# A change to a kernel

A Trainium2 kernel in raw Bass. Each change is traced through the code before it is run; then its result is given, and at the end why.

## The inputs

From the reference program:

~~~python
kernel_name = 'mk_decoder_preln_d4_seqx_r8_1f1ff6'
~~~

The reference program's inputs, by name, type and shape:

~~~text
x: float32 [8, 256, 128]
ctx_1024: float32 [8, 512, 128]
mask_BxSxS2_ik1: int32 [8, 256, 512]
mask_SxS2_ik0: int32 [256, 512]
L0_attn_wq: float32 [128, 1024]
L0_attn_wk_down: float32 [128, 64]
L0_attn_wv_down: float32 [128, 64]
L0_attn_wk_up: float32 [32, 128]
L0_attn_wv_up: float32 [32, 128]
L0_attn_wo: float32 [1024, 128]
L0_xattn_w_q: float32 [128, 128]
L0_xattn_w_k: float32 [128, 128]
L0_xattn_w_v: float32 [128, 128]
L0_xattn_w_o: float32 [128, 128]
L0_ffn_gate_w: float32 [16, 128]
L0_ffn_w1: float32 [16, 128, 512]
L0_ffn_w2: float32 [16, 512, 128]
L1_attn_Wq: float32 [8, 128, 16]
L1_attn_bq: float32 [8, 16]
L1_attn_Wk: float32 [8, 128, 16]
L1_attn_bk: float32 [8, 16]
L1_attn_Wv: float32 [8, 128, 16]
L1_attn_bv: float32 [8, 16]
L1_attn_Wc2q: float32 [8, 16, 8]
L1_attn_bc2q: float32 [8, 8]
L1_attn_Wo: float32 [128, 128]
L1_attn_bo: float32 [128]
L1_attn_g1: float32 [128]
L1_attn_beta1: float32 [128]
L1_attn_g2: float32 [128]
L1_attn_beta2: float32 [128]
L1_attn_W1: float32 [128, 512]
L1_attn_b1: float32 [512]
L1_attn_Wm: float32 [512, 8]
L1_attn_bm: float32 [8]
L1_attn_Wqo: float32 [8, 512]
L1_attn_bqo: float32 [512]
L1_attn_W2: float32 [512, 128]
L1_attn_b2: float32 [128]
L1_xattn_Wq: float32 [128, 128]
L1_xattn_bq: float32 [128]
L1_xattn_Wk: float32 [128, 128]
L1_xattn_bk: float32 [128]
L1_xattn_Wv: float32 [128, 128]
L1_xattn_bv: float32 [128]
L1_xattn_Wo: float32 [128, 128]
L1_xattn_bo: float32 [128]
L1_ffn_gate_query: float32 [16, 128]
L1_ffn_log_temp: float32 []
L1_ffn_w1: float32 [16, 128, 512]
L1_ffn_b1: float32 [16, 512]
L1_ffn_w2: float32 [16, 512, 128]
L1_ffn_b2: float32 [16, 128]
L2_attn_Wq: float32 [128, 1024]
L2_attn_Wkv: float32 [128, 512]
L2_attn_Wo: float32 [1024, 128]
L2_attn_bo: float32 [128]
L2_xattn_Wq: float32 [128, 128]
L2_xattn_bq: float32 [128]
L2_xattn_Wk: float32 [128, 128]
L2_xattn_bk: float32 [128]
L2_xattn_Wv: float32 [128, 128]
L2_xattn_bv: float32 [128]
L2_ffn_gate_w: float32 [8, 128]
L2_ffn_expert_gate: float32 [8, 352, 128]
L2_ffn_expert_up: float32 [8, 352, 128]
L2_ffn_expert_down: float32 [8, 128, 352]
L2_ffn_shared_gate: float32 [352, 128]
L2_ffn_shared_up: float32 [352, 128]
L2_ffn_shared_down: float32 [128, 352]
L3_attn_Wa: float32 [3072, 128]
L3_attn_Wout_w: float32 [128, 1024]
L3_attn_Wout_b: float32 [128]
L3_xattn_Wq: float32 [128, 128]
L3_xattn_bq: float32 [128]
L3_xattn_Wk: float32 [128, 128]
L3_xattn_bk: float32 [128]
L3_xattn_Wv: float32 [128, 128]
L3_xattn_bv: float32 [128]
L3_xattn_Wo: float32 [128, 128]
L3_xattn_bo: float32 [128]
L3_ffn_router_w: float32 [32, 128]
L3_ffn_router_b: float32 [32]
L3_ffn_weights1: float32 [32, 128, 32]
L3_ffn_bias1: float32 [32, 32]
L3_ffn_weights2: float32 [32, 32, 128]
L3_ffn_bias2: float32 [32, 128]
~~~

## The kernel

This version passes the check below. Parts that the changes do not touch are left out, as marked.

~~~python
import concourse.bass as bass
from concourse import mybir
from concourse.alu_op_type import AluOpType as ALU
from contextlib import ExitStack
import struct
import numpy as np
F32 = mybir.dt.float32
BF16 = mybir.dt.bfloat16
I32 = mybir.dt.int32
U32 = mybir.dt.uint32
ACT = mybir.ActivationFunctionType
AX = mybir.AxisListType.X
P = 128
B = 8
S = 256
QT = S // P
NT = B * QT
KX = 512
EPS = 1e-5
# ... lines 20 to 26 stand in the diff
MASKED = -1e30
KEPT_A = 3968
KEPT_X = 1800
class Step:
    def __init__(self, sem, per_pass):
        self.sem, self.per_pass = sem, per_pass
# ... lines 33 to 38 left out
        self.sem, self.per_batch = sem, per_batch
def wait_tally(eng, tally, b, k):
    if b * tally.per_batch + k > 0:
        eng.wait_ge(tally.sem, b * tally.per_batch + k)
# ... lines 43 to 70 left out
        self.sem = ctx.enter_context(nc.semaphore(name + "_weights_ahead"))
# ... lines 72 to 87 left out
def plan_cross(a, cfg):
# ... lines 89 to 93 left out
    a.take("w_o", [1, P])
# ... lines 95 to 100 left out
def plan_rows(a, cfg):
    nkc, heads, kd = cfg["kchunks"], cfg["chunks"] * P // cfg["kd"], cfg["kd"]
    if cfg.get("latent"):
        a.take("q_turned", [heads, P])
        a.take("k_up", [kd])
        a.take("v_up", [kd])
        a.take("o_heads", [heads, P])
# ... lines 108 to 122 left out
def plan_fidelity(a, cfg):
# ... lines 124 to 132 left out
    a.take("w_o", [2, P])
    for n, shape in (("rows", [4, P]), ("w_1t", [4, P]), ("w_qot", [4, P]), ("w_2", [4, P]), ("b_2", [P])):
        a.take("tail_" + n, shape, loaded=False)
def attention_cross(nc, x_sb, const, w, cfg, ahead):
    H, HD, KT = 16, 8, KX // P
    qk_bias, out_bias, masked = cfg.get("qk_bias"), cfg.get("out_bias"), cfg.get("masked")
    scale = cfg["scale"]
    GH = 4
    GROUPS = H // GH
    HALF = H // 2
    T_BANKS, S_SLOTS = 3, 2
# ... lines 144 to 163 stand in the diff
        both.append(("t", (u, 0), off))
        both += places.get((s, 1), [])
        both.append(("t", (u, 1), off))
# ... lines 167 to 175 stand in the diff
    with ExitStack() as ctx:
        sb = lambda n, s, d=F32: ctx.enter_context(nc.sbuf_tensor(cfg["name"] + n, s, d))
        ps = lambda n, s, d=F32: ctx.enter_context(nc.psum_tensor(cfg["name"] + n, s, d))
        sem = Semaphores(nc, ctx, cfg["name"])
        w_q, w_k, w_v, w_o = (ahead.tiles[n] for n in ("w_q", "w_k", "w_v", "w_o"))
# ... lines 181 to 193 left out
        xn = sb("xn", [P, QT, P])
        xT = sb("xT", [P, S])
        whole = {"q": sb("q_whole", [P, S]), "k": sb("k_whole", [P, KX])}
        rest = {"q": sb("q_rest", [P, S]), "k": sb("k_rest", [P, KX])}
# ... lines 198 to 204 stand in the diff
        v = sb("v", [P, 2, KT, H, 32])
        mx = sb("mx", [P, QT, H])
        mrest = sb("mrest", [P, QT, H])
        mparts = sb("mparts", [P, QT, 8, H], BF16)
        m_rows = sb("m_rows", [P, 2, S], BF16)
# ... lines 210 to 213 left out
        headsT = sb("headsT", [P, S])
        ps_s = ps("ps_s", [P, S_SLOTS, 2, BANK])
        ps_t = ps("ps_t", [P, T_BANKS, BANK])
        ps_o = ps("ps_o", [P, 2, S])
        tally = lambda n, per_batch: Tally(sem(n), per_batch)
        cleared, filled, two_made = sem("cleared"), sem("filled"), sem("two_made")
        mask_loaded, mask_made = sem("mask_loaded"), sem("mask_made")
# ... lines 221 to 237 stand in the diff
            wait_tally(eng, full[o[0]], o[2], place_in(o[0], o[1]) + 1)
        def wait_out(eng, o):
            wait_tally(eng, out[o[0]], o[2], place_in(o[0], o[1]) + 1)
        def t_bank(o):
            return ps_t[:, t_place[o] % T_BANKS, :]
        def s_bank(o):
            return ps_s[:, s_place[o] % S_SLOTS]
        def outputs(g):
            return ps_o[:, g % 2, :]
        def split(eng, name, steps, b):
# ... lines 248 to 256 left out
        with nc.Block() as block:
            @block.sync
            def _(sp):
# ... lines 260 to 264 left out
                for kind, k, b in order:
                    par = b % 2
                    if kind == "ln" and b >= 2:
                        wait_out(sp, ("v", 0, b - 2))
                        sp.dma_start(sources[:, par, :], w["ctxT"][b]).then_inc(src_loaded.sem, 16)
                    if kind == "split":
                        wait_tally(sp, q_split, b, 4)
                        sp.dma_start(q_dram[0:3].rearrange("i p k -> p i k"), parts["q"][:]).then_inc(q_stored.sem, 16)
                        sp.dma_start(q_dram[3:5].rearrange("i p k -> p i k"), parts["q"][:, 0:2, :]).then_inc(q_stored.sem, 16)
                        wait_tally(sp, k_split, b, 4)
                        sp.dma_start(k_dram[:].rearrange("i p k -> p i k"), parts["k"][:]).then_inc(k_stored.sem, 16)
# ... lines 276 to 284 stand in the diff
                            wait_tally(sp, full["t"], b - 2, 2 * QUARTER * (k + 1))
                        elif k == 0:
                            sp.wait_ge(filled, 2 * (b + 1))
                        wait_tally(sp, q_stored, b, 32)
                        for a in range(3):
                            sp.dma_start(q_stack[24 * a:24 * a + 24, par, heads],
                                         q_dram[a:a + 3].rearrange("i (d h) k -> (i d) h k", h=H)[:, heads]
                                         ).then_inc(stacked[k].sem, 16)
                        wait_tally(sp, k_stored, b, 16)
                        for a in range(3):
                            sp.dma_start(k_stack[24 * a:24 * a + 24, par, heads],
                                         k_dram[:].rearrange("i (d h) k -> (i d) h k", h=H)[:, heads]
                                         ).then_inc(stacked[k].sem, 16)
            @block.gpsimd
            def _(pool):
                pool.memset(two_ones[:], ONE_PAIR).then_inc(two_made, 1)
                pool.memset(mparts[:], 0.0).then_inc(cleared, 1)
                for kind, k, b in order:
                    if kind == "ln":
# ... lines 304 to 309 left out
                    if kind == "x" and out_bias:
                        wait_tally(pool, ln_done, b + 1, 0)
                        rows = x_sb[:, b * QT:(b + 1) * QT, :]
                        pool.tensor_tensor(rows, rows, b_o[:].rearrange("p (a k) -> p a k", a=1).broadcast_to([P, QT, P]),
                                           ALU.add).then_inc(biased.sem, 1)
                    if kind == "split":
                        for quarter in stacked:
                            wait_tally(pool, quarter, b, 0)
                        if b > 0:
                            wait_out(pool, ("q", 0, b))
                            split(pool, "q", q_split, b)
                        wait_out(pool, ("k", 0, b))
                        split(pool, "k", k_split, b)
            @block.vector
            def _(dve):
                for o in order:
                    kind, k, b = o
                    par = b % 2
                    if kind == "ln":
# ... lines 329 to 336 left out
                    if kind == "ln_rest":
                        wait_tally(dve, ln_pool, b, 1)
                        wait_tally(dve, full["x"], b, 0)
# ... lines 340 to 342 left out
                    if kind == "split" and b == 0:
                        wait_out(dve, ("q", 0, b))
                        split(dve, "q", q_split, b)
# ... lines 346 to 353 left out
                    if kind == "s":
# ... lines 355 to 357 left out
                        if masked:
                            for t in range(QT):
                                span = s_bank(o)[:, t, :]
                                last = dve.tensor_tensor_reduce(span, span, mask_q[:, t, :], 1.0, 2 * MASKED, ALU.add, ALU.max,
                                                                accum_out=mx[:, t, k:k + 1])
                        else:
                            last = dve.tensor_reduce(mx[:, :, k], s_bank(o), AX, ALU.max)
                        last.then_inc(out["s"].sem, 1)
                    if kind == "negate":
                        hs = slice(HALF * k, HALF * (k + 1))
                        wait_tally(dve, out["s"], b, HALF * (k + 1))
                        if k == 0:
                            wait_tally(dve, full["m"], b, 0)
                        else:
                            wait_tally(dve, full["m"], b, 1)
                        dve.tensor_scalar(mparts[:, :, 0, hs], mx[:, :, hs], -1.0, None, ALU.mult).then_inc(m_steps.sem, 1)
                        wait_tally(dve, m_steps, b, 4 * k + 1)
                        dve.scalar_tensor_tensor(mparts[:, :, 1, hs], mx[:, :, hs], -1.0, mparts[:, :, 0, hs], ALU.mult,
                                                 ALU.subtract).then_inc(m_steps.sem, 1)
                        dve.scalar_tensor_tensor(mrest[:, :, hs], mx[:, :, hs], -1.0, mparts[:, :, 0, hs], ALU.mult,
# ... lines 378 to 387 stand in the diff
                            wait_tally(dve, pv_done, b - 1, 0)
                        for t in range(KT):
                            last = dve.tensor_tensor(v[:, par, t, :, 0:HD],
                                                     s_bank(o)[:, 0, t * P:(t + 1) * P].rearrange("p (h d) -> p h d", h=H),
                                                     b_v[:].rearrange("p (h d) -> p h d", h=H), ALU.add)
                        last.then_inc(out["v"].sem, 1)
                    if kind == "norm":
                        wait_full(dve, o)
                        blocks = s_bank(o).rearrange("p t (h c) -> p t h c", c=32)
                        dve.reciprocal(inverse[:], blocks[:, :, :, HD]).then_inc(inverted.sem, 1)
                        wait_tally(dve, inverted, b, 1)
                        wait_tally(dve, full["turned"], b, 0)
                        for t in range(QT):
                            last = dve.tensor_tensor(heads_out[:, t], blocks[:, t, :, 0:HD],
# ... lines 402 to 413 stand in the diff
                    lower = slice(P // 2, P)
                    for stack, words in ((q_stack, const["zero"]), (k_stack, two_ones)):
                        dst = stack[lower, par].rearrange("p h k -> p (h k)").bitcast(F32)
                        act.activation(dst, words[lower, 0:1].broadcast_to(list(dst.shape)), ACT.Copy).then_inc(filled, 1)
                act.wait_ge(two_made, 1)
                fill_stacks(0)
                for o in order:
                    kind, k, b = o
                    par = b % 2
                    if kind == "split" and b == 0:
                        fill_stacks(1)
                    if kind == "x":
                        wait_full(act, o)
                        act.activation(xT[:], t_bank(o)[:, 0:S], ACT.Copy).then_inc(out["x"].sem, 1)
                    if kind == "q":
# ... lines 429 to 432 left out
                        if qk_bias:
                            act.activation(whole["q"][:], t_bank(o)[:, 0:S], ACT.Identity, bias=b_q[:]).then_inc(out["q"].sem, 1)
                        else:
                            act.activation(whole["q"][:], t_bank(o)[:, 0:S], ACT.Copy).then_inc(out["q"].sem, 1)
                    if kind == "k":
                        wait_full(act, o)
                        wait_tally(act, k_split, b, 0)
                        if qk_bias:
                            act.activation(whole["k"][:], t_bank(o), ACT.Identity, bias=b_k[:]).then_inc(out["k"].sem, 1)
                        else:
                            act.activation(whole["k"][:], t_bank(o), ACT.Copy).then_inc(out["k"].sem, 1)
                    if kind == "v" and not qk_bias:
# ... lines 445 to 449 left out
                        act.activation(v[:, par, :, :, 0:HD], s_bank(o)[:, 0, :].rearrange("p (t h d) -> p t h d", t=KT, h=H),
                                       ACT.Copy).then_inc(out["v"].sem, 1)
                    if kind == "t":
                        u, j = k
                        wait_full(act, o)
                        read = H * b + u - RING
# ... lines 456 to 461 stand in the diff
                            wait_tally(act, full["norm"], b, 0)
# ... lines 463 to 469 stand in the diff
                for o in order:
                    kind, k, b = o
                    par = b % 2
                    if o in t_place and t_place[o] >= T_BANKS:
                        wait_out(pe, t_users[t_place[o] - T_BANKS])
                    if o in s_place and s_place[o] >= S_SLOTS:
                        wait_out(pe, s_users[s_place[o] - S_SLOTS])
                    if kind == "x":
                        if b == 0:
                            keep_clock(pe, const, t_bank(o), 10)
                        wait_tally(pe, ln_done, b + 1, 0)
                        for t in range(QT):
                            last = pe.transpose(t_bank(o)[:, t * P:(t + 1) * P], xn[:, t, :], const["ident"][:])
                        last.then_inc(full["x"].sem, 1)
                    if kind == "q":
# ... lines 485 to 487 left out
                        pe.matmul(t_bank(o)[:, 0:S], w_q, xT[:], start=True, stop=True).then_inc(full["q"].sem, 1)
                    if kind == "k":
                        if b >= 2:
                            wait_tally(pe, src_loaded, b - 2, 16)
                        pe.matmul(t_bank(o), w_k, sources[:, par, :], start=True, stop=True).then_inc(full["k"].sem, 1)
                    if kind == "v":
                        for t in range(KT):
                            last = pe.matmul(s_bank(o)[:, 0, t * P:(t + 1) * P], sources[:, par, t * P:(t + 1) * P], w_v, start=True, stop=True)
                        last.then_inc(full["v"].sem, 1)
                    if kind == "s":
                        if b == 0 and k == 0:
                            pe.wait_ge(cleared, 2)
                            keep_clock(pe, const, s_bank(o)[:, 0, :], 24)
                        if k % QUARTER == 0:
                            wait_tally(pe, stacked[k // QUARTER], b, 6 * 16)
                        for t in range(QT):
                            last = pe.matmul(s_bank(o)[:, t, :], q_stack[0:MAX_ROW, par, k, t * P:(t + 1) * P], k_stack[0:MAX_ROW, par, k, :],
                                             start=True, stop=True)
                        last.then_inc(full["s"].sem, 1)
# ... lines 507 to 513 stand in the diff
                        u, j = k
# ... lines 515 to 521 stand in the diff
                            if masked:
                                last = pe.matmul(dst, const["ident_bf"][:], mask_k[:, kt, :], start=False, stop=True)
                        last.then_inc(full["t"].sem, 1)
                    if kind in ("values_first", "values_second"):
                        if kind == "values_first":
# ... lines 527 to 534 stand in the diff
                                h = GH * k + j
                                last = pe.matmul(outputs(k)[32 * j:32 * j + 32, :], v[:, par, t, h, :], p_ring[:, h % RING, t * S:(t + 1) * S],
                                                 start=(t == 0), stop=(t == KT - 1), skip_group_check=True)
                        if kind == "values_second":
                            last.then_inc(pv_done.sem, 1)
                    if kind == "norm":
                        wait_tally(pe, o_done, b, GROUPS)
                        for t in range(QT):
                            for g in range(GROUPS):
                                last = pe.transpose(s_bank(o)[:, t, g * P:(g + 1) * P], oT[:, g, t * P:(t + 1) * P], const["ident"][:])
                        last.then_inc(full["norm"].sem, 1)
                    if kind == "turned":
                        wait_out(pe, ("norm", 0, b))
                        for t in range(QT):
# ... lines 549 to 561 stand in the diff
    R = P // kd
    RS = cfg.get("group", R)
    GROUPS = R // RS
    U = C * GROUPS
    causal, rope, latent, out_bias = cfg.get("causal"), cfg.get("rope"), cfg.get("latent"), cfg.get("out_bias")
# ... lines 567 to 569 left out
    G = B * C
# ... lines 571 to 577 left out
    order = []
    def put(kind, b, k=0):
        if 0 <= b < B:
            order.append((kind, b, k))
    if latent:
        order.append(("absorb", 0, 0))
    for u in range(-2 * U, B * U + 2 * U + 1):
        b, part = divmod(u, U)
        first, second = cfg["slots"][part]
        ends = lambda i: i % GROUPS == GROUPS - 1
        put("scores", b, part)
        put("max", b, part)
        for kind, k, off in first:
            put(kind, b + off, k)
# ... lines 592 to 596 left out
        if ends(u - 1):
            put("inverse", *divmod((u - 1) // GROUPS, C))
        for kind, k, off in second:
            put(kind, b + off, k)
        if ends(u - 2):
            for kind in ("spread", "values", "outputs"):
                put(kind, *divmod((u - 2) // GROUPS, C))
    consumer = {"x": "act", "spread": "act", "y": "dve", "q": cfg["q_to"], "k": cfg["k_to"], "v": cfg["v_to"]}
    items = [o for o in order if o[0] in consumer]
# ... lines 606 to 616 left out
    with ExitStack() as ctx:
        sb = lambda n, s, d=F32: ctx.enter_context(nc.sbuf_tensor(name + n, s, d))
        ps = lambda n, s, d=F32: ctx.enter_context(nc.psum_tensor(name + n, s, d))
        sem = Semaphores(nc, ctx, name)
# ... lines 621 to 623 left out
        w_o = sb("w_o", [P, C, P])
# ... lines 625 to 659 left out
        inverted, widened = sem("inverted"), sem("widened")
        turn_full = sem("turn_full")
        copied = {"act": sem("act_copied"), "dve": sem("dve_copied")}
        pv_full, o_done, x_done = sem("pv_full"), sem("o_done"), sem("x_done")
# ... lines 664 to 693 left out
        with nc.Block() as block:
            @block.sync
            def _(sp):
                if ahead.own:
                    ahead.load(sp)
                if not latent:
                    sp.dma_start(w_o[:], w["w_o"]).then_inc(w_o_in, 16)
# ... lines 701 to 703 left out
            def _(pool):
                if out_bias:
                    ahead.loaded(pool)
                for o in order:
                    kind, b, k = o
                    if kind == "ln":
# ... lines 710 to 716 left out
                    if kind == "inverse":
                        g = b * C + k
                        pool.wait_ge(inverted, g + 1)
# ... lines 720 to 731 left out
            def _(dve):
                if rope:
                    ahead.loaded(dve)
                for o in order:
                    kind, b, k = o
                    g = b * C + k
                    if kind == "absorb":
                        dve.wait_ge(absorbed, 2)
                        dve.tensor_copy(w_o[:].rearrange("p c k -> p (c k)"), ps_s[:, 1, 0:C * P]).then_inc(absorb_out, 1)
                    if kind == "ln":
# ... lines 742 to 749 left out
                    if kind == "ln_rest":
# ... lines 751 to 791 left out
                    if kind == "inverse":
                        dve.wait_ge(exp_done, (g + 1) * R)
                        dve.reciprocal(inverse[:, g % SUM_RING], sums[:, g % SUM_RING]).then_inc(inverted, 1)
                    if kind == "outputs":
                        dve.wait_ge(pv_full, g + 1)
                        wait_taken(dve, ("spread", b, k))
                        dve.tensor_tensor(oT[:, b % 2, k, :], ps_o[:, 0:S], spread[:, g % 2, :], ALU.mult).then_inc(o_done, 1)
# ... lines 799 to 805 left out
            def _(act):
                for o in order:
                    kind, b, k = o
                    g = b * C + k
                    if kind == "absorb":
                        act.wait_ge(absorbed, 1)
                        act.activation(w_q[:], ps_s[:, 0, 0:C * P], ACT.Copy, scale=-cfg["scale"]).then_inc(absorb_out, 1)
                    if kind == "x":
                        wait_item(act, o)
                        act.activation(xT[:], item_bank(o)[:, 0:S], ACT.Copy).then_inc(took["act"], 1)
                    if kind in ("q", "k", "v") and consumer[kind] == "act":
                        dst, src, took_it = projected(act, o)
                        act.activation(dst, src, ACT.Copy, scale=cfg["q_scale"] if kind == "q" else 1.0).then_inc(took_it, 1)
# ... lines 819 to 828 left out
                    if kind == "turn":
                        for n, c, j, slot in heads_of(b, k):
                            if copy_engine(n) == "act":
# ... lines 832 to 834 left out
                                act.activation(probsT[:, n % T_RING, 0:used], ps_p[:, n % 2, 0:used], ACT.Copy).then_inc(copied["act"], 1)
                    if kind == "spread":
                        wait_item(act, o)
                        if g >= 2:
                            act.wait_ge(o_done, g - 1)
                        act.activation(spread[:, g % 2, :], item_bank(o)[:, 0:S], ACT.Copy).then_inc(took["act"], 1)
            @block.tensor
            def _(pe):
                ahead.loaded(pe)
                for o in order:
# ... lines 845 to 880 left out
                    if kind == "scores":
# ... lines 882 to 892 left out
                        for t in range(QT):
                            for n, c, j, slot in heads_of(b, k):
                                rows = slice(kd * j, kd * (j + 1))
                                last = pe.matmul(ps_s[:, n % s_banks, S * t:S * t + keys_of(t)], qT[rows, par, c, t * P:(t + 1) * P],
# ... lines 897 to 913 left out
                    if kind == "values":
# ... lines 915 to 918 left out
                        if g >= 1:
                            pe.wait_ge(o_done, g)
# ... lines 921 to 927 left out
                    if kind == "y":
                        pe.wait_ge(o_done, (b + 1) * C)
# ... lines 930 to 935 left out
def attention_masked(nc, x_sb, const, w, name, ahead):
# ... lines 937 to 941 left out
    order = []
    def put(kind, b, k=0):
        if 0 <= b < B:
            order.append((kind, b, k))
# ... lines 946 to 963 left out
    with ExitStack() as ctx:
        sb = lambda n, s, d=F32: ctx.enter_context(nc.sbuf_tensor(name + n, s, d))
        ps = lambda n, s, d=F32: ctx.enter_context(nc.psum_tensor(name + n, s, d))
        sem = Semaphores(nc, ctx, name)
# ... lines 968 to 990 left out
        copied, inverted, pv_full, x_done = sem("copied"), sem("inverted"), sem("pv_full"), sem("x_done")
# ... lines 992 to 997 left out
        with nc.Block() as block:
# ... lines 999 to 1023 left out
            def _(dve):
                for o in order:
# ... lines 1026 to 1060 left out
                    if kind == "values":
                        dve.wait_ge(exp_done, u + 1)
                        dve.reciprocal(inverse[:, par, k:k + 1], sums[:, par, k:k + 1]).then_inc(inverted, 1)
                        dve.wait_ge(pv_full, u + 1)
                        dve.wait_ge(inverted, u + 1)
                        rows = x_sb[:, b * QT + k, :]
# ... lines 1067 to 1069 left out
            def _(act):
                for o in order:
                    kind, b, k = o
                    u, par = b * QT + k, b % 2
                    if kind == "x":
                        wait_item(act, o)
                        act.activation(xT[:], ps_m[:, 0:S], ACT.Copy).then_inc(took["act"], 1)
# ... lines 1077 to 1094 left out
                    if kind == "turn":
# ... lines 1096 to 1098 left out
                        act.activation(probsT[:, u % 3, :], ps_p[:, u % 2, :], ACT.Copy).then_inc(copied, 1)
# ... lines 1100 to 1153 left out
    for _ in range(times):
        pe.matmul(bank, const["ones_bf"][:], wide, start=True, stop=True)
def normalize_all(nc, x_sb, xn, xT, const, name, to_dram=(), stored=None, loads=()):
    with ExitStack() as ctx:
        sb = lambda n, s, d=F32: ctx.enter_context(nc.sbuf_tensor(name + n, s, d))
        sem = Semaphores(nc, ctx, name)
# ... lines 1160 to 1165 left out
        turned, copied = sem("turned"), sem("copied")
        with nc.Block() as block:
# ... lines 1168 to 1191 left out
            def _(act):
                for c in range(4 if xT is not None else 0):
                    act.wait_ge(turned, 4 * (c + 1))
                    act.activation(xT[:, c * BANK:(c + 1) * BANK], ps_x[:, c, :], ACT.Copy).then_inc(copied, 1)
# ... lines 1196 to 1205 left out
def ffn_argmax_experts(nc, x_sb, const, w, cfg):
# ... lines 1207 to 1211 left out
    LN_PART, H_RING, LAG = NT // 2, 4, 2
    HALF = NT // 2
    BARRED = 1e30
    with ExitStack() as ctx:
        sb = lambda n, s, d=F32: ctx.enter_context(nc.sbuf_tensor(cfg["name"] + n, s, d))
        sem = Semaphores(nc, ctx, cfg["name"])
# ... lines 1218 to 1241 left out
        y_out, t_full, x_done, stored = sem("y_out"), sem("t_full"), sem("x_done"), sem("stored")
# ... lines 1243 to 1247 left out
        t_bank = ps[:, 7, :]
        logit_bank = lambda half: ps[:, 4 + 2 * half, 0:HALF * E].rearrange("p (t e) -> p t e", t=HALF)
        with nc.Block() as block:
# ... lines 1251 to 1270 left out
            def _(dve):
# ... lines 1272 to 1316 left out
                for blk in range(NB):
                    dve.wait_ge(t_full, blk + 1)
                    tiles = slice(blk * TB, (blk + 1) * TB)
                    dve.tensor_tensor(x_sb[:, tiles, :], x_sb[:, tiles, :], t_bank.rearrange("p (t d) -> p t d", t=TB), ALU.add).then_inc(
                        x_done, 1)
            @block.scalar
            def _(act):
                for c in range(NB):
                    act.wait_ge(x_turned, TB * (c + 1))
                    act.activation(xT[:, c * BANK:(c + 1) * BANK], ps[:, c, :], ACT.Copy).then_inc(x_copied, 1)
                def chosen(blk):
                    act.wait_ge(oh_full, blk + 1)
                    act.activation(ohT[:, blk * BANK:(blk + 1) * BANK], oh_bank(blk), ACT.Copy).then_inc(oh_out, 1)
# ... lines 1330 to 1332 left out
                for m in range(N):
# ... lines 1334 to 1341 left out
                    if done >= 0 and m - LAG - 2 == done * CH + CH - 1:
# ... lines 1343 to 1345 left out
                        act.activation(yT[:, done % 2, :], y_bank(done), ACT.Relu).then_inc(y_out, 1)
                act.wait_ge(h_read, N)
                act.wait_ge(t_full, NB - 2)
                act.activation(yT[:, (NB - 1) % 2, :], y_bank(NB - 1), ACT.Relu).then_inc(y_out, 1)
            @block.tensor
            def _(pe):
# ... lines 1352 to 1356 left out
                def turn_choice(blk):
                    pe.wait_ge(route, ROUTE * (blk * TB // HALF + 1))
# ... lines 1359 to 1372 left out
                def down(m):
                    blk, c = divmod(m, CH)
                    if c == 0:
                        if blk >= 2:
                            pe.wait_ge(y_out, blk - 1)
# ... lines 1378 to 1381 left out
                def turn_back(blk):
                    pe.wait_ge(y_out, blk + 1)
# ... lines 1384 to 1418 left out
def ffn_routed_experts(nc, x_sb, const, w, cfg, follow):
# ... lines 1420 to 1422 left out
    TILE = 2 * P
# ... lines 1424 to 1428 left out
    W_RING, Y_RING, H_RING, LN_PART, PART, LOAD_PART = 4, 4, 4, NT // 2, 4, 6
    LOADS = -(-SPARE // LOAD_PART)
    tables = const["tile_tables"]
    with ExitStack() as ctx:
        sb = lambda n, s, d=F32: ctx.enter_context(nc.sbuf_tensor(cfg["name"] + n, s, d))
        sem = Semaphores(nc, ctx, cfg["name"])
# ... lines 1435 to 1475 left out
        h_full, gate_out, h_out, y_full, y_out = (sem(n) for n in ("h_full", "gate_out", "h_out", "y_full", "y_out"))
# ... lines 1477 to 1485 left out
        t_bank = lambda n: ps[:, 4 + n % 2, 0:TILE]
        y_bank = lambda n: ps[:, 6 + n % 2, 0:2 * P]
        with nc.Block() as block:
# ... lines 1489 to 1511 left out
            def _(pool):
# ... lines 1513 to 1534 left out
                for s in range(SPARE):
                    pool.wait_ge(homes, 3 * (s // LOAD_PART + 1))
                    pool.wait_ge(y_out, FIRST + s + 1)
# ... lines 1538 to 1541 left out
                    if s + W_RING < SPARE:
                        pool.wait_ge(y_full, FIRST + s + 1)
                        fetch_weights(s + W_RING)
            @block.vector
            def _(dve):
# ... lines 1547 to 1627 left out
                def products(n):
                    for i, (c0, rows) in enumerate(parts):
                        m = HC * n + i
                        dve.wait_ge(gate_out, m + 1)
                        if i == 0 and n >= 2:
                            dve.wait_ge(y_full, n - 1)
                        dve.tensor_tensor(hid[0:rows, n % 2, i, :], gated[0:rows, m % H_RING, :], h_bank(m)[0:rows, TILE:2 * TILE],
                                          ALU.mult).then_inc(h_out, 1)
                def result(n):
                    dve.wait_ge(y_full, n + 1)
                    full = y_bank(n).rearrange("p (a d) -> p a d", a=2)
                    if n < FIRST:
                        dve.tensor_tensor(x_sb[:, 2 * n:2 * n + 2, :], x_sb[:, 2 * n:2 * n + 2, :], full, ALU.add).then_inc(y_out, 1)
# ... lines 1641 to 1644 left out
                    dve.tensor_copy(y[:, s % Y_RING], full).then_inc(y_out, 1)
# ... lines 1646 to 1662 left out
                dve.wait_ge(y_out, FIRST)
# ... lines 1664 to 1672 left out
            def _(act):
                for c in range(NT // 4):
                    act.wait_ge(x_turned, 4 * (c + 1))
                    act.activation(xT[:, c * BANK:(c + 1) * BANK], ps[:, c, :], ACT.Copy).then_inc(x_copied, 1)
                act.wait_ge(route, 2)
                act.activation(prob[:], logits[:], ACT.Exp).then_inc(exped, 1)
                for c in range(NT // 4):
                    part = slice(4 * c, 4 * c + 4)
                    act.activation(xn[:, 1, part, 0:P], xn[:, 0, part, 0:P], ACT.Copy).then_inc(doubled, 1)
                def gates(n):
                    for i, (c0, rows) in enumerate(parts):
# ... lines 1684 to 1687 left out
                        act.activation(gated[0:rows, m % H_RING, :], h_bank(m)[0:rows, 0:TILE], ACT.Silu).then_inc(gate_out, 1)
                def turned_copy(n):
# ... lines 1690 to 1692 left out
                    act.activation(slotsT[:, n % 2, :], t_bank(n), ACT.Copy).then_inc(rows_out, 1)
# ... lines 1694 to 1701 left out
            def _(pe):
# ... lines 1703 to 1744 left out
                def down(n):
                    wt = weights_of(n)
                    pe.wait_ge(h_out, HC * (n + 1))
                    if n >= 2:
                        pe.wait_ge(y_out, n - 1)
# ... lines 1750 to 1753 left out
                    last.then_inc(y_full, 1)
# ... lines 1755 to 1778 left out
def ffn_capacity_experts(nc, x_sb, const, w, cfg, follow):
    E, HID = 16, 512
    CAP = int(1.25 * NT * P / E)
    HC = HID // P
    PLACES = E * CAP
    HALF = CAP // 2
    PART, Y_RING, LN_PART = 4, 4, NT // 2
    PT = PLACES // P
    with ExitStack() as ctx:
        sb = lambda n, s, d=F32: ctx.enter_context(nc.sbuf_tensor(cfg["name"] + n, s, d))
        sem = Semaphores(nc, ctx, cfg["name"])
# ... lines 1790 to 1822 left out
        h_full, h_out, y_full, y_out = sem("h_full"), sem("h_out"), sem("y_full"), sem("y_out")
# ... lines 1824 to 1828 left out
        t_bank = lambda e: ps[:, 1 + e % 2, 0:CAP]
        h_bank = lambda e, k: ps[:, 4 + 2 * (e % 2) + k, 0:2 * CAP]
        y_bank = lambda e: ps[0:HALF, 3 * (e % 2), 0:2 * P]
        with nc.Block() as block:
# ... lines 1833 to 1851 left out
            def _(pool):
# ... lines 1853 to 1864 left out
                for e in range(E):
                    pool.wait_ge(homes, 3 * (e // PART + 1))
                    pool.wait_ge(y_out, e + 1)
# ... lines 1868 to 1872 left out
            def _(dve):
# ... lines 1874 to 1924 left out
                def turned_copy(e):
# ... lines 1926 to 1928 left out
                    dve.tensor_copy(slotsT[:, e % 2, :], t_bank(e)).then_inc(rows_out, 1)
# ... lines 1930 to 1940 left out
                for e in range(E):
# ... lines 1942 to 1945 left out
                    dve.wait_ge(y_full, e + 1)
                    if e >= Y_RING:
                        dve.wait_ge(y_stored[e % Y_RING], 32 * (e // Y_RING))
                    dve.tensor_copy(y[:, e % Y_RING], y_bank(e).rearrange("p (a d) -> p a d", a=2)).then_inc(y_out, 1)
# ... lines 1950 to 1955 left out
            def _(act):
                for c in range(NT // 4):
                    act.wait_ge(x_turned, 4 * (c + 1))
                    act.activation(xT[:, c * BANK:(c + 1) * BANK], ps[:, 4 + c, :], ACT.Copy).then_inc(x_copied, 1)
# ... lines 1960 to 1962 left out
                for n in range(E // PART):
                    act.dma_start(slots[:, 2 * PART * n:2 * PART * (n + 1), :],
                                  slot_dram[n * PART * CAP:(n + 1) * PART * CAP].rearrange("(t p) d -> p t d", p=HALF)).then_inc(
                                      slots_in[n], 16)
                for e in range(E):
                    if e >= 2:
                        act.wait_ge(y_full, e - 1)
# ... lines 1970 to 1974 left out
            def _(pe):
# ... lines 1976 to 2017 left out
                def back_to_model(e):
                    pe.wait_ge(h_out, 2 * e + 2)
                    if e >= 2:
                        pe.wait_ge(y_out, e - 1)
# ... lines 2022 to 2036 left out
def ffn_choosing_experts(nc, x_sb, const, w, cfg, follow):
    E, HID, CAP, ROUNDS = 16, 512, int(S * 2.0 / 16), 6
# ... lines 2039 to 2041 left out
    J = B // BQ
    ROWS = J * P
    with ExitStack() as ctx:
        sb = lambda n, s, d=F32: ctx.enter_context(nc.sbuf_tensor(cfg["name"] + n, s, d))
        sem = Semaphores(nc, ctx, cfg["name"])
# ... lines 2047 to 2074 left out
        rows = sb("rows", [P, E * J, P])
# ... lines 2076 to 2089 left out
        h_full, h_out, y_full, y_out = sem("h_full"), sem("h_out"), sem("y_full"), sem("y_out")
        even_back, odd_back, summed = sem("even_back"), sem("odd_back"), sem("summed")
        t_bank = lambda e: ps[:, 1 + e % 2, 0:ROWS]
# ... lines 2093 to 2286 left out
def attention_fidelity(nc, x_sb, y_all, const, w, name, tail_loads, tail_loaded, ahead, follow):
    H, HD, NQ = 8, 16, 8
    PAIRS, GROUPS, RING3 = H // 2, 2, 3
    HALF, TILT, SIN_PART, EPS_COS = 0.5, 0.1, 10.0, 1e-8
# ... lines 2291 to 2298 left out
    order = []
    def put(kind, b, k=0):
        if 0 <= b < B:
            order.append((kind, b, k))
# ... lines 2303 to 2361 left out
    with ExitStack() as ctx:
        sb = lambda n, s, d=F32: ctx.enter_context(nc.sbuf_tensor(name + n, s, d))
        ps = lambda n, s, d=F32: ctx.enter_context(nc.psum_tensor(name + n, s, d))
        sem = Semaphores(nc, ctx, name)
        w_q, w_k, w_v, w_c, w_o = (ahead.tiles[n] for n in ("w_q", "w_k", "w_v", "w_c", "w_o"))
# ... lines 2367 to 2408 left out
        inverted, widened, pv_full, o_done, y_out = sem("inverted"), sem("widened"), sem("pv_full"), sem("o_done"), sem("y_out")
# ... lines 2410 to 2426 left out
        with nc.Block() as block:
# ... lines 2428 to 2503 left out
            def _(dve):
# ... lines 2505 to 2507 left out
                for o in order:
# ... lines 2509 to 2554 left out
                    if kind == "fid":
# ... lines 2556 to 2559 left out
                        for a in range(2):
# ... lines 2561 to 2564 left out
                            for t in range(QT):
                                split = lambda ap: ap.rearrange("p (t k) -> p t k", t=QT)
# ... lines 2567 to 2606 left out
                    if kind == "y":
                        wait_item(dve, o)
                        dve.wait_ge(based, b + 1)
                        rows = y_all[:, b * QT:(b + 1) * QT, :]
# ... lines 2611 to 2667 left out
            def _(pe):
# ... lines 2669 to 2671 left out
                for o in order:
# ... lines 2673 to 2732 left out
                    if kind in ("cw", "dots"):
# ... lines 2734 to 2739 left out
                        for t in range(QT):
                            for a in range(2):
                                j = 2 * (k % 2) + a
                                rows = slice(32 * j, 32 * j + 32)
# ... lines 2744 to 2788 left out
    sem = Semaphores(nc, ctx, name)
# ... lines 2790 to 2796 left out
def fidelity_tail(nc, x_sb, y_all, const, t, name):
# ... lines 2798 to 2801 left out
    with ExitStack() as ctx:
        sb = lambda n, s: ctx.enter_context(nc.sbuf_tensor(name + n, s, F32))
        ps = lambda n, s: ctx.enter_context(nc.psum_tensor(name + n, s, F32))
        sem = t["semaphores"]
# ... lines 2806 to 2824 left out
        with nc.Block() as block:
# ... lines 2826 to 2832 left out
                pool.wait_ge(t["sem"], LOADED)
# ... lines 2834 to 2913 left out
                act.wait_ge(t["sem"], LOADED)
# ... lines 2915 to 2929 left out
            def _(pe):
                pe.wait_ge(t["sem"], LOADED)
# ... lines 2932 to 2961 left out
                for i in range(NB):
                    for a in range(TB):
                        rows = slice(32 * a, 32 * a + 32)
# ... lines 2965 to 2967 left out
def attention_fidelity_layer(nc, x_sb, const, w, cfg, ahead, follow):
    name = cfg["name"]
    with ExitStack() as ctx:
        y_all = ctx.enter_context(nc.sbuf_tensor(name + "y_all", [P, NT, P], F32))
# ... lines 2972 to 2978 left out
        sem = Semaphores(nc, own, "start_")
# ... lines 2980 to 2996 left out
def decoder(nc, x, out, const_in, layers):
    experts = {"L0f": ffn_capacity_experts, "L1f": ffn_choosing_experts, "L2f": ffn_routed_experts, "L3f": ffn_argmax_experts}
    with ExitStack() as ctx:
        x_sb = ctx.enter_context(nc.sbuf_tensor("x_sb", [P, NT, P], F32))
# ... lines 3001 to 3037 left out
        with nc.semaphore("stored") as stored, nc.Block() as block:
# ... lines 3039 to 3092 left out
def layouts(I):
# ... lines 3094 to 3109 left out
    order=[h for p in pairs for h in p]
# ... lines 3111 to 3166 left out
ROWS={
# ... lines 3168 to 3179 left out
def kernel(**inputs):
# ... lines 3181 to 3184 left out
    def dram(name, a):
        arrays[name] = np.ascontiguousarray(a)
        return nc.dram_tensor(name, arrays[name].shape, mybir.dt.from_np(arrays[name].dtype), kind="ExternalInput").ap()
# ... lines 3188 to 3199 left out
~~~

## The check

Each version is built for the chip and then run in the instruction-level simulator with its race detector on. The run must end, and the outputs must be finite and agree with the reference within bounds. A version can fail by a data race, a semaphore race, a deadlock, NaN or inf, wrong values, a read of memory that it has not written, or a refusal by the build. The simulator fills memory that was never written with NaN and refuses most reads of bytes that still belong to an earlier tile.

## Change 1, to the kernel above

~~~diff
--- before.py
+++ after.py
@@ -20,7 +20,7 @@
 QUARTER = 4
 MAX_ROW = P - 3
 ONE_PAIR = struct.unpack("<f", struct.pack("<I", 0x3f803f80))[0]
-LAG = 12
+LAG = 13
 RING = 8
 BANK = 512
 MASKED_FINITE = -1e9
@@ -144,20 +144,19 @@
     places = {}
     def put(kind, k, time, phase):
         places.setdefault((time % H, phase), []).append((kind, k, 1 - time // H))
-    for kind, k, time, phase in (("ln", 0, -15, 1), ("ln_rest", 0, -15, 3), ("x", 0, -14, 3), ("q", 0, -12, 2), ("k", 0, -11, 2),
-                                 ("split", 0, -11, 3), ("stack", 0, -5, 3), ("stack", 1, -4, 3), ("stack", 2, -3, 3),
-                                 ("stack", 3, -2, 3), ("v", 0, 3, 3), ("negate", 0, 7, 3), ("m", 0, 9, 3),
+    for kind, k, time, phase in (("ln", 0, -19, 1), ("ln_rest", 0, -18, 1), ("x", 0, -16, 3), ("q", 0, -14, 2), ("k", 0, -13, 2),
+                                 ("split", 0, -13, 3), ("stack", 0, -7, 3), ("stack", 1, -6, 3), ("stack", 2, -5, 3),
+                                 ("stack", 3, -3, 3), ("v", 0, 3, 3), ("negate", 0, 7, 3), ("m", 0, 9, 3),
                                  ("negate", 1, 15, 3), ("m", 1, 17, 3)):
         put(kind, k, time, phase)
     for g in range(GROUPS):
         ends = LAG + GH * g + GH - 1
-        put("values_first", g, ends + (1 if g == 2 else 2), 3)
-        put("values_second", g, ends + (2 if g == 2 else 3), 2)
-        put("outputs", g, ends + (3 if g == 2 else 4), 1)
+        put("values_first", g, ends + 2, 3)
+        put("values_second", g, ends + 3, 2)
+        put("outputs", g, ends + 4, 1)
     put("norm", 0, LAG + 22, 2)
-    put("turned", 0, LAG + 24, 2)
-    put("project", 0, LAG + 25, 2)
-    put("add", 0, LAG + 25, 3)
+    put("turned", 0, LAG + 25, 1)
+    put("y", 0, LAG + 26, 2)
     both = []
     for s in range(H):
         u, off = (s - LAG) % H, 1 if s >= LAG else 0
@@ -167,9 +166,9 @@
         both += places.get((s, 2), [])
         both.append(("s", s, 1))
         both += places.get((s, 3), [])
-    order = [(kind, k, seq + off) for seq in range(-2, B + 2) for kind, k, off in both if 0 <= seq + off < B]
-    t_users = [o for o in order if o[0] in ("t", "x", "q", "k", "turned")]
-    s_users = [o for o in order if o[0] in ("s", "m", "v", "norm")]
+    order = [(kind, k, seq + off) for seq in range(-3, B + 3) for kind, k, off in both if 0 <= seq + off < B]
+    t_users = [o for o in order if o[0] in ("t", "x", "q", "k", "m", "turned")]
+    s_users = [o for o in order if o[0] in ("s", "v", "norm", "y")]
     t_place = {o: n for n, o in enumerate(t_users)}
     s_place = {o: n for n, o in enumerate(s_users)}
     assert len(order) == len(set(order))
@@ -198,7 +197,6 @@
         parts = {"q": sb("q_parts", [P, 3, S], BF16), "k": sb("k_parts", [P, 3, KX], BF16)}
         q_dram = nc.dram_tensor(cfg["name"] + "q_dram", [5, P, S], BF16)
         k_dram = nc.dram_tensor(cfg["name"] + "k_dram", [3, P, KX], BF16)
-        m_dram = nc.dram_tensor(cfg["name"] + "m_dram", [2, 3, H, S], BF16)
         two_ones = sb("two_ones", [P, 1])
         q_stack = sb("q_stack", [P, 2, H, S], BF16)
         k_stack = sb("k_stack", [P, 2, H, KX], BF16)
@@ -221,17 +219,16 @@
         src_loaded = tally("src_loaded", 16)
         ln_done, ln_pool, biased = tally("ln_done", 3 * QT + 1), tally("ln_pool", 1), tally("biased", 1)
         full = {n: tally(n + "_full", c) for n, c in (("x", 1), ("q", 1), ("k", 1), ("v", 1), ("s", H), ("m", 2), ("t", 2 * H),
-                                                     ("norm", 1), ("turned", 1))}
+                                                     ("norm", 1), ("turned", 1), ("y", 1))}
         out = {n: tally(n + "_out", c) for n, c in (("x", 1), ("q", 1), ("k", 1), ("v", 1), ("s", H), ("m", 2), ("t", 2 * H),
-                                                   ("norm", 1), ("turned", 1))}
+                                                   ("norm", 1), ("turned", 1), ("y", 1))}
         q_split, k_split = tally("q_split", 4), tally("k_split", 4)
         q_stored, k_stored = tally("q_stored", 32), tally("k_stored", 16)
-        m_stored = [tally(f"m_stored_{j}_", 16) for j in range(2)]
-        m_stacked = [tally(f"m_stacked_{j}_", 16) for j in range(2)]
+        m_stacked = [tally(f"m_stacked_{j}_", 3 * 16) for j in range(2)]
         stacked = [tally(f"stacked_{j}_", 6 * 16) for j in range(H // QUARTER)]
         m_steps = tally("m_steps", 8)
         pv_done, o_done = tally("pv_done", GROUPS), tally("o_done", GROUPS)
-        inverted, y_full, y_out = tally("inverted", 1), tally("y_full", 1), tally("y_out", 1)
+        inverted = tally("inverted", 1)
         def place_in(kind, k):
             return 2 * k[0] + k[1] if kind == "t" else (k if kind in ("s", "m") else 0)
         def wait_full(eng, o):
@@ -276,9 +273,9 @@
                     if kind == "m":
                         heads = slice(HALF * k, HALF * (k + 1))
                         wait_out(sp, ("m", k, b))
-                        sp.dma_start(m_dram[k].rearrange("i h k -> (i h) k"), m_rows[0:3 * H, k]).then_inc(m_stored[k].sem, 16)
-                        wait_tally(sp, m_stored[k], b, 16)
-                        sp.dma_start(q_stack[MAX_ROW:MAX_ROW + 3, par, heads], m_dram[k][:, heads]).then_inc(m_stacked[k].sem, 16)
+                        for i in range(3):
+                            sp.dma_start(q_stack[MAX_ROW + i:MAX_ROW + i + 1, par, heads],
+                                         m_rows[H * i + HALF * k:H * i + HALF * (k + 1), k]).then_inc(m_stacked[k].sem, 16)
                     if kind == "stack":
                         heads = slice(QUARTER * k, QUARTER * (k + 1))
                         if b >= 2:
@@ -378,10 +375,6 @@
                                                  ALU.subtract).then_inc(m_steps.sem, 1)
                         wait_tally(dve, m_steps, b, 4 * k + 3)
                         dve.tensor_tensor(mparts[:, :, 2, hs], mrest[:, :, hs], mparts[:, :, 1, hs], ALU.subtract).then_inc(m_steps.sem, 1)
-                    if kind == "m":
-                        wait_full(dve, o)
-                        wait_tally(dve, m_stored[k], b, 0)
-                        dve.tensor_copy(m_rows[:, k], s_bank(o)[:, 0, :].bitcast(BF16)[:, 0:S]).then_inc(out["m"].sem, 1)
                     if kind == "v" and qk_bias:
                         wait_full(dve, o)
                         if b >= 2:
@@ -402,12 +395,12 @@
                                                      inverse[:, t, :].rearrange("p (h c) -> p h c", c=1).broadcast_to([P, H, HD]),
                                                      ALU.mult)
                         last.then_inc(out["norm"].sem, 1)
-                    if kind == "add":
-                        wait_tally(dve, y_full, b, 1)
+                    if kind == "y":
+                        wait_full(dve, o)
                         if out_bias:
                             wait_tally(dve, biased, b, 1)
                         rows = x_sb[:, b * QT:(b + 1) * QT, :]
-                        dve.tensor_tensor(rows, rows, outputs(1).rearrange("p (t k) -> p t k", t=QT), ALU.add).then_inc(y_out.sem, 1)
+                        dve.tensor_tensor(rows, rows, s_bank(o)[:, 0, 0:S].rearrange("p (t k) -> p t k", t=QT), ALU.add).then_inc(out["y"].sem, 1)
             @block.scalar
             def _(act):
                 def fill_stacks(par):
@@ -456,6 +449,10 @@
                         if read >= 0 and j == 0 and u % GH == 0:
                             wait_tally(act, pv_done, 0, read // GH + 1)
                         act.activation(p_ring[:, u % RING, j * BANK:(j + 1) * BANK], t_bank(o), ACT.Exp, scale=scale).then_inc(out["t"].sem, 1)
+                    if kind == "m":
+                        wait_full(act, o)
+                        wait_tally(act, m_stacked[k], b, 0)
+                        act.activation(m_rows[:, k], t_bank(o).bitcast(BF16)[:, 0:S], ACT.Copy).then_inc(out["m"].sem, 1)
                     if kind == "outputs":
                         wait_tally(act, pv_done, b, k + 1)
                         if k == 0:
@@ -463,7 +460,7 @@
                         act.activation(oT[:, k, :], outputs(k), ACT.Copy).then_inc(o_done.sem, 1)
                     if kind == "turned":
                         wait_full(act, o)
-                        wait_tally(act, y_full, b, 0)
+                        wait_tally(act, full["y"], b, 0)
                         act.activation(headsT[:], t_bank(o)[:, 0:S], ACT.Copy).then_inc(out["turned"].sem, 1)
             @block.tensor
             def _(pe):
@@ -507,7 +504,7 @@
                     if kind == "m":
                         wait_tally(pe, m_steps, b, 4 * (k + 1))
                         for t in range(QT):
-                            last = pe.transpose(s_bank(o)[:, 0, :].bitcast(BF16)[:, t * P:(t + 1) * P],
+                            last = pe.transpose(t_bank(o).bitcast(BF16)[:, t * P:(t + 1) * P],
                                                 mparts[:, t, :, :].rearrange("p a h -> p (a h)"), const["ident_bf"][:])
                         last.then_inc(full["m"].sem, 1)
                     if kind == "t":
@@ -515,7 +512,7 @@
                         if j == 0 and u % HALF == 0:
                             if masked and b == 0 and u == 0:
                                 pe.wait_ge(mask_made, 2)
-                            wait_tally(pe, m_stacked[u // HALF], b, 16)
+                            wait_tally(pe, m_stacked[u // HALF], b, 3 * 16)
                         for t in (0, 1):
                             dst, kt = t_bank(o)[:, t * S:(t + 1) * S], 2 * j + t
                             last = pe.matmul(dst, k_stack[:, par, u, kt * P:(kt + 1) * P], q_stack[:, par, u, :], start=True, stop=not masked)
@@ -527,8 +524,6 @@
                             wait_tally(pe, out["t"], b, 2 * GH * (k + 1))
                             if k == 0:
                                 wait_out(pe, ("v", 0, b))
-                            if k == 1:
-                                wait_tally(pe, y_out, b, 0)
                             wait_tally(pe, o_done, b, k)
                         for t in ((0, 1) if kind == "values_first" else (2, 3)):
                             for j in range(GH):
@@ -549,13 +544,11 @@
                             last = pe.transpose(t_bank(o)[:, t * P:(t + 1) * P], heads_out[:, t].rearrange("p h d -> p (h d)"),
                                                 const["ident"][:])
                         last.then_inc(full["turned"].sem, 1)
-                    if kind == "project":
+                    if kind == "y":
                         wait_out(pe, ("turned", 0, b))
-                        if b < B - 1:
-                            wait_tally(pe, o_done, b + 1, 1)
                         for t in range(QT):
-                            last = pe.matmul(outputs(1)[:, t * P:(t + 1) * P], headsT[:, t * P:(t + 1) * P], w_o[:, 0, :], start=True, stop=True)
-                        last.then_inc(y_full.sem, 1)
+                            last = pe.matmul(s_bank(o)[:, 0, t * P:(t + 1) * P], headsT[:, t * P:(t + 1) * P], w_o[:, 0, :], start=True, stop=True)
+                        last.then_inc(full["y"].sem, 1)
         sem.clear()
 def attention_rows(nc, x_sb, const, w, cfg, ahead, follow):
     C, kd = cfg["chunks"], cfg["kd"]
~~~

### Trace

1. Hunks in order.
 - `LAG` goes from 12 to 13.
 - The schedule table moves `ln`, `ln_rest`, `x`, `q`, `k`, `split` and the four `stack` items earlier. The g == 2 special case goes. `turned` moves, and `project`/`add` become `y`.
 - The sequence range becomes -3..B+2. `m` moves from `s_users` to `t_users`, and `y` joins `s_users`.
 - `m_dram` is gone.
 - Tallies: `y` joins `full`/`out`, `m_stored`, `y_full` and `y_out` are gone, and `m_stacked` counts 48.
 - SP: `m` becomes three SBUF-to-SBUF DMAs.
 - DVE: the `m` copy is gone and `y` reads an s bank.
 - ACT: gains the `m` copy, and `turned` waits on `full["y"]`.
 - PE: `m` writes a t bank, `t` waits for 48, values drop the `y_out` wait, and `y` writes an s bank.

2. Order of items. Taking s(0) of a batch as time 0, t(u) stands at 13+u: s=13..15 give u=0..2 with off 1, and s=0..12 give u=3..15 with off 0. The others, written time.phase:
 - ln -19.1, ln_rest -18.1, x -16.3, q -14.2, k -13.2, split -13.3.
 - stacks at -7, -6, -5 and -3, all phase 3.
 - v 3.3, negate0 7.3, m0 9.3, negate1 15.3, m1 17.3.
 - values_first 18+4g (.3), values_second 19+4g (.2), outputs 20+4g (.1).
 - norm 35.2, turned 38.1, y 39.2.

 Does the range cover all of these? Offsets are 1 - time//16: -19 gives 3, and 39 gives -1. Batch 0 therefore needs seq -3, and batch B-1 needs seq B. Both lie in range(-3, B+3).

3. Deadlock needs a wait on an item that stands later in the common order. Stack waits: `wait_tally(sp, full["t"], b - 2, 2 * QUARTER * (k + 1))`. In batch b's frame, t(u) of b-2 is at u-19. Stack 0 needs u=3 at -16, stack 1 u=7 at -12, stack 2 u=11 at -8, and stack 3 u=15 at -4, against -7.3, -6.3, -5.3 and -3.3. The tightest is -4 against -3.3, still earlier.

4. The p ring. ACT waits for `pv_done` at `read // GH + 1`, with read = 16b+u-8. For u=0 (time 13) that is group 2 of b-1, at 27.2-16 = 11.2. For u=4 (17), group 3 of b-1 at 15.2. For u=8 (21), own group 0 at 19.2. For u=12 (25), group 1 at 23.2. For b=0, u=0 and u=4 give read below 0 and skip the wait. All are earlier, with `values_second` always delayed uniformly.

5. Remaining order edges. Outputs g=0 at 20.1 waits for norm of b-1 at 19.2: earlier. The v write needs the values of b-2 (`pv_done, b - 1, 0`), ended at 31.2-32 = -0.8, before 3.3. `ln` on SP waits for v of b-2 at 3.3-32, long before -19.1. Pool's split at -13.3 waits for the stacks of b-1, the last at -19.3. t(0) at 13 follows m0 at 9.3, and t(8) at 21 follows m1 at 17.3. Key (9,3) holds stack 0 of b+1 before m0 of b. SP may block there on `q_stored` of b+1, whose split stands at 3.3 in this frame and depends on nothing from m0. No cycle.

6. t banks. PE writes place n after `wait_out(pe, t_users[t_place[o] - T_BANKS])`. Consumers of t, x, q, k, m and turned are all ACT. For m, `place_in` gives k, so the awaited value is 2b+k+1, incremented by the new ACT copy on `out["m"]`. Each t slot is a whole 2 KiB bank (512 fp32), so ACT's read of one place and PE's write of the next are in different banks. Reuse is closed by that wait.

7. s banks. `y` takes its own slot, `s_bank(o)[:, 0, 0:S]`, 256 fp32. DVE increments `out["y"]`, and PE waits for it two places later. `y` and `norm` stand before s(7) and s(3) of their steps. The two y matmuls use disjoint columns and each is a single start/stop, so clearing bits in between loses no partial sum.

8. Removed `y_out` wait in values: it guarded outputs(1) against the residual add. Who else touches `ps_o` now? Only PE values and ACT outputs. Both halves share one bank, so a collision is possible unless ordered. `wait_tally(pe, o_done, b, k)` makes values g wait for every earlier outputs copy, and outputs waits for `pv_done` k+1 while PE issues nothing there. Groups are not interleaved either: second g at 19+4g, next first at 22+4g.

9. Legality of the m path. PE transposes bf16 into a bf16 view of the t bank, with unit step and 128-element runs. ACT reads bf16 PSUM and writes bf16 SBUF. The Trainium skill's PSUM page allows ScalarE reads of any dtype at an element-size multiple, and restricts only writes. Shapes are [128,256] on both sides.

10. `m_rows` reuse. ACT waits `m_stacked[k], b, 0` = 48b before writing `m_rows[:, k]`. SP issues b's three DMAs only after `wait_out(sp, ("m", k, b))`. So DMAs of two batches never share an in-flight count, and PE's 48(b+1) needs all three at 16 each. First trip: 0 then 48. Middle b=3: 144 then 192. Last b=7: 336 then 384. The DMA page's warning about partial counts is met, since only the full total is awaited.

11. Addressing. A transposed row is a*16+h. For k=1, i=2 the source is rows 40..47, part 2 of heads 8..15. The destination is partition 127, heads 8..15: 8*256 elements, matching the source's 8*256 in order. The source partition comes from dim 0 (8 rows), and the destination's later dims (8 heads of 256) stay within partition 127's row. The same bytes formerly arrived through DRAM. The views are [1,8,256] against [8,256]; does the builder demand equal ranks? No printed line settles this, and the Trainium skill does not say. It stays a residual risk.

12. `q_stack` rows 125..127, earlier readers and writers. t matmuls of b-2 were awaited by SP's own stack waits, issued before m in SP's order. The zero fill was awaited through `filled` at stack 0 for b=0 and b=1. Score matmuls read rows 0:125 only, so they are disjoint.

13. `mparts`. negate0 of b+1 waits for `full["m"]` 2(b+1), and negate1 of b for 2b+1. PE's m waits for `m_steps` 4(k+1). The DVE copy that vanished carried only its own full and stored waits. `headsT`: ACT waits for `full["y"]` at b, i.e. y of b-1, before overwriting.

14. The `ln` interior, the hidden part of `q` and the ACT `v` branch are left out and are not judged. The printed `ln_rest` wait on `full["x"]` concerns batch b-1, at -32.3. Space: no on-chip tensor changes, and PSUM stays at 4+3+1 = 8 banks.

15. Weighing. No backward wait, shared bank or ambiguous count was found. The riskiest new access is the direct DMA from `m_rows` into rows 125..127. Its data order is closed by `wait_out(sp, ("m", k, b))` and by PE's wait for 48. What remains is a build refusal over the unequal ranks. The forecast is that the version passes.

Verdict before the run: it passes the check (chance of passing: 83 in 100).

### Result

The version passed the check.

## Why change 1 passed

A near version failed with a semaphore race:

~~~text
SemaphoreRace: PE (I-4253) waits for semaphore $166 L0x_m_stacked_0_ >= 16, which can be met by SP (I-2299) (incremented it to 16) and also by SP (I-2301) (incremented it to 48): on hardware the wait may pass after either.
~~~

From that version to this one:

~~~diff
--- before.py
+++ after.py
@@ -513,5 +513,5 @@
                             if masked and b == 0 and u == 0:
                                 pe.wait_ge(mask_made, 2)
-                            wait_tally(pe, m_stacked[u // HALF], b, 16)
+                            wait_tally(pe, m_stacked[u // HALF], b, 3 * 16)
                         for t in (0, 1):
                             dst, kt = t_bank(o)[:, t * S:(t + 1) * S], 2 * j + t
~~~

The easiest place to break was the new copy of the row maxima into `q_stack`. Two chained DMAs per batch and half, one into `m_dram` and one on `m_stacked` into `q_stack`, became three on `m_stacked`, `for i in range(3):`, each with `.then_inc(m_stacked[k].sem, 16)` and each filling one of partitions 125, 126 and 127. Score-side `t` matmuls read all 128 rows, so all three must have landed. The line that holds this is `wait_tally(pe, m_stacked[u // HALF], b, 3 * 16)`, matched by the tally's per-batch count `3 * 16`: 48 for batch 0, 384 for batch 7. ACT's `wait_tally(act, m_stacked[k], b, 0)` keeps the next batch's `m_rows` write behind the same total.

The near version waited for 16. Its message says that PE (I-4253) could be released by SP (I-2299), which brought the count to 16, and also by SP (I-2301), which brought it to 48; these are likely the first and third of the three DMAs for half 0 of batch 0. The message shows the deciding rule: an increment that the wait did not count, but that can stand in for one it counted so that the wait can also be met by it, races when it is ordered neither after the wait nor after the increments that the wait counted. The Trainium skill's DMA page adds that DMAs in flight on one semaphore can fill a count together, so only the full total proves the data landed. Stale rows on a chip are likely with 16; not run.

The trace in hindsight. The forecast was right, and step 10 decided it: 48 for batch 0, 144 then 192 for b=3, 336 then 384 for b=7 all recount. One value is wrong: step 5 puts the values of b-2 at "31.2-32 = -0.8", but 31.2 is time 31, phase 2, so the place is time -1, phase 2; the conclusion that it precedes 3.3 stands. The doubt of step 11 over [1,8,256] against [8,256] is settled for this build. Step 14 leaves the omitted lines unjudged. Steps 6 to 8 close the bank moves from printed waits.

To carry over. When one DMA is split into several on the same semaphore, check that the per-batch count and every consumer's wait rise to the sum of all increments, and that the next batch's DMAs cannot start before that sum is reached.
